# A change to a kernel

A Trainium2 kernel in raw Bass. Each change is traced through the code before it is run; then its result is given, and at the end why.

## The inputs

From the reference program:

~~~python
kernel_name = 'mk_vit_tower_cls_d1_tok_img256_3d28b0'
~~~

The reference program's inputs, by name, type and shape:

~~~text
x: float32 [2, 64, 64, 256]
cls_tok: float32 [1, 1, 256]
L0_tok_qkv_w: float32 [768, 256]
L0_tok_qkv_b: float32 [768]
L0_tok_proj_w: float32 [256, 256]
L0_tok_proj_b: float32 [256]
L0_attn_ke_w1: float32 [256, 256]
L0_attn_ke_b1: float32 [256]
L0_attn_ke_w2: float32 [256, 16]
L0_attn_ke_b2: float32 [16]
L0_attn_qe_w1: float32 [256, 256]
L0_attn_qe_b1: float32 [256]
L0_attn_qe_w2: float32 [256, 16]
L0_attn_qe_b2: float32 [16]
L0_attn_v_w: float32 [256, 256]
L0_attn_v_b: float32 [256]
L0_attn_out_ln_g: float32 [256]
L0_attn_out_ln_b: float32 [256]
L0_attn_out_w: float32 [256, 256]
L0_attn_out_b: float32 [256]
L0_attn_set_weights: float32 [4]
L0_attn_pos_weight: float32 []
L0_attn_gate_w1: float32 [256, 128]
L0_attn_gate_b1: float32 [128]
L0_attn_gate_w2: float32 [128, 1]
L0_attn_gate_b2: float32 [1]
L0_attn_lke_w1: float32 [256, 256]
L0_attn_lke_b1: float32 [256]
L0_attn_lke_w2: float32 [256, 16]
L0_attn_lke_b2: float32 [16]
L0_attn_surprise_scale: float32 []
L0_attn_surprise_bias: float32 []
L0_attn_resonance_scale: float32 []
L0_attn_resonance_threshold: float32 []
L0_attn_ltm_weight: float32 []
L0_attn_pos_freqs: float32 [16]
L0_attn_ltm_binding_mem: complex64 [16, 256]
L0_attn_ltm_count: float32 []
L0_ffn_attention_mask: float32 [8, 1, 1, 4096]
L0_ffn_wr: float32 [256, 1]
L0_ffn_br: float32 [1]
L0_ffn_w1: float32 [256, 1024]
L0_ffn_b1: float32 [1024]
L0_ffn_w2: float32 [1024, 256]
L0_ffn_b2: float32 [256]
~~~

## The kernel

This version passes the check below. Parts that the changes do not touch are left out, as marked.

~~~python
from contextlib import ExitStack
import numpy as np
import concourse.bass as bass
from concourse import mybir
ALU = mybir.AluOpType
ACT = mybir.ActivationFunctionType
AX_X = mybir.AxisListType.X
F32 = mybir.dt.float32
BF16 = mybir.dt.bfloat16
I32 = mybir.dt.int32
P = 128
B, IMG, DIM = 2, 64, 256
KC = DIM // P
WIN, HEADS = 8, 8
HD = DIM // HEADS
WTOK = WIN * WIN
NPAIR = B * IMG * IMG // P
UNIT = 4
NUNIT = NPAIR // UNIT
UTOK = UNIT * P
TPB = IMG * IMG // P
CLS = NPAIR
NT = NPAIR + 1
EPS = 1e-5
SCALE = HD ** -0.5
C_ID, C_TRI, C_STRICT, C_ONES = 0, P, 2 * P, 3 * P
C_COS = 4 * P
C_SIN = C_COS + HD
C_HEAD = C_SIN + HD
C_POS = C_HEAD + 4
C_SEG = C_POS + TPB
NCONST = C_SEG + 8 * TPB
def after(eng, sem, value):
    if not isinstance(value, int) or value > 0:
        eng.wait_ge(sem, value)
def tokenizer(nc, g, x_t, qkv_w_t, proj_w_t):
    with ExitStack() as ctx:
        sb = lambda name, shape, dt=F32: ctx.enter_context(nc.sbuf_tensor(name, shape, dt))
        sem = lambda name: ctx.enter_context(nc.semaphore(name))
# ... lines 40 to 61 left out
        p_ready, pt_copied, out0_copied, out1_copied = sem("p_ready"), sem("pt_copied"), sem("out0_copied"), sem("out1_copied")
        h_copied = sem("h_copied")
        ps_qk, ps_v, ps_tq, ps_sc, ps_pt, ps_av0, ps_av1, ps_proj = g["bank"]
        const, h, raw = g["const"], g["h"], g["raw"]
# ... lines 66 to 69 left out
        LAST = NPAIR
        def live(s, lag):
            return not isinstance(s, int) or 0 <= s - lag < LAST
        def steps(eng, step):
            for s in range(UNIT):
# ... lines 75 to 80 left out
        def o_rows(q, c, pair):
            return o_t[q * HD:(q + 1) * HD, c, :].rearrange("p (r w n) -> p w r n", r=WIN, w=WIN)[:, 2 * pair:2 * pair + 2]
        def o_head(ps, q):
            return ps[q * HD:(q + 1) * HD, :].rearrange("p (w h r n) -> p w h r n", w=2, h=4, r=WIN)[:, :, q]
        def unit_done(s, j):
            return j == 2 and (not isinstance(s, int) or s >= UNIT)
        with nc.Block() as block:
            @block.sync
            def _(sp):
                sp.dma_start(wqkv[:, :, :], qkv_w_t.rearrange("(k p) n -> p k n", p=P)).then_inc(w_loaded, 16)
                sp.dma_start(wproj[:, :, :], proj_w_t.rearrange("(k p) n -> p k n", p=P)).then_inc(w_loaded, 16)
                def load(s, j, u):
                    after(sp, v_ready, s - 3)
                    sp.dma_start(xt[:, j, :, :], x_t[:, u, :, j * P:(j + 1) * P]
                                 .rearrange("(k p) a n -> p k (a n)", p=P)).then_inc(x_loaded[j], 16)
                for j in range(UNIT):
                    sp.dma_start(xt[:, j, :, :], x_t[:, 0:1, j * P:(j + 1) * P]
                                 .rearrange("(k p) a n -> p k (a n)", p=P)).then_inc(x_loaded[j], 16)
                with sp.Fori(1, NUNIT) as u:
                    for j in range(UNIT):
                        sp.wait_ge(v_ready, u * UNIT + j - 3)
                        sp.dma_start(xt[:, j, :, :], x_t[:, bass.ds(u, 1), j * P:(j + 1) * P]
                                     .rearrange("(k p) a n -> p k (a n)", p=P)).then_inc(x_loaded[j], 16)
            @block.tensor
            def _(pe):
                pe.wait_ge(w_loaded, 32)
                def project(u, half):
                    after(pe, h_copied, (u - 1) * 2 + half)
                    for i in range(2):
                        po, tile = ps_proj[:, i * DIM:(i + 1) * DIM], 2 * half + i
                        for k in range(KC):
                            nc.tensor.matmul(po, o_t[:, k, tile * P:(tile + 1) * P], wproj[:, k, :], start=(k == 0), stop=False)
                        t = nc.tensor.matmul(po, ones3[:, :], bias3[:, 3 * DIM:4 * DIM], start=False, stop=True)
                    t.then_inc(proj_ready, 1)
                def step(s, j, u):
                    if live(s, 0):
                        pe.wait_ge(x_loaded[j], u * 16 + 16)
                        after(pe, rope_done, s)
                        for k in range(KC):
                            nc.tensor.matmul(ps_qk[:, :], xt[:, j, k, :], wqkv[:, k, 0:2 * DIM], start=(k == 0), stop=False)
                        nc.tensor.matmul(ps_qk[:, :], ones3[:, :], bias3[:, 0:2 * DIM], start=False, stop=True).then_inc(qk_ready, 1)
                        after(pe, v_copied, s)
                        for k in range(KC):
                            nc.tensor.matmul(ps_v[:, 0:DIM], xt[:, j, k, :], wqkv[:, k, 2 * DIM:3 * DIM], start=(k == 0), stop=False)
                        nc.tensor.matmul(ps_v[:, 0:DIM], ones3[:, :], bias3[:, 2 * DIM:3 * DIM], start=False, stop=True).then_inc(v_ready, 1)
                    if live(s, 1):
                        pe.wait_ge(rope_added, s)
                        after(pe, kblk_done, s - 1)
                        for c in range(4):
                            t = nc.tensor.transpose(ps_tq[:, c * P:(c + 1) * P], qk_rot[:, c * P:(c + 1) * P], ident)
                        t.then_inc(tq_ready, 1)
                    if unit_done(s, j):
                        pe.wait_ge(out0_copied, (u - 1) * UNIT + UNIT)
                        pe.wait_ge(out1_copied, (u - 1) * UNIT + UNIT)
# ... lines 135 to 166 left out
            def _(dve):
                def step(s, j, u):
# ... lines 169 to 203 left out
                    if live(s, 1):
# ... lines 205 to 208 left out
                        nc.vector.reciprocal(sinv[:, :], ssum[:, :]).then_inc(inv_done, 1)
                    if j == 3 and (not isinstance(s, int) or s >= UNIT):
                        dve.wait_ge(h_copied, u * 2)
                        for i in range(UNIT):
                            nc.vector.bn_stats(raw[:, bass.ds(((u - 1) * UNIT + i) * 6, 6)],
                                               h[:, bass.ds(((u - 1) * UNIT + i) * DIM, DIM)])
                steps(dve, step)
                nc.vector.bn_stats(raw[:, CLS * 6:NT * 6], h[:, CLS * DIM:NT * DIM])
            @block.gpsimd
            def _(pool):
                def step(s, j, u):
                    if live(s, 0):
                        pool.wait_ge(rope_done, s + 1)
                        after(pool, tq_ready, s)
                        nc.gpsimd.tensor_tensor(qk_rot[:, :], rope_c[:, :], rope_s[:, :], ALU.add).then_inc(rope_added, 1)
                    if live(s, 1):
                        pool.wait_ge(inv_done, s)
                        nc.gpsimd.tensor_tensor(probs[:, :, :], probs[:, :, :], sinv[:, :].unsqueeze(2).to_broadcast([P, HEADS, WTOK]),
                                                ALU.mult).then_inc(p_ready, 1)
                steps(pool, step)
            @block.scalar
            def _(act):
                def move_h(u, half):
                    act.wait_ge(proj_ready, (u - 1) * 2 + half + 1)
                    nc.scalar.activation(h[:, bass.ds(((u - 1) * 2 + half) * 2 * DIM, 2 * DIM)], ps_proj[:, :], ACT.Copy).then_inc(h_copied, 1)
                def step(s, j, u):
                    if live(s, 0):
                        act.wait_ge(v_ready, s + 1)
                        after(act, av_ready, s - 3)
                        for c in range(KC):
                            for w in range(2):
                                t = nc.scalar.activation(v_half[c * WTOK:(c + 1) * WTOK, j, w, :],
                                                         ps_v[w * WTOK:(w + 1) * WTOK, c * P:(c + 1) * P], ACT.Copy)
                        t.then_inc(v_copied, 1)
                    if live(s, 1):
                        act.wait_ge(tq_ready, s)
                        after(act, sc_ready, s - 1)
                        nc.scalar.activation(q_t[:, :, :], ps_tq[:, 0:2 * P].rearrange("p (k n) -> p k n", k=KC), ACT.Copy).then_inc(qt_copied, 1)
                    if unit_done(s, j):
                        move_h(u, 0)
                    if live(s, 2):
                        act.wait_ge(pt_ready, s - 1)
                        after(act, av_ready, s - 2)
                        nc.scalar.activation(p_t[:, :, :, :], ps_pt[:, :].rearrange("p (c w n) -> p c w n", c=4, w=2), ACT.Copy).then_inc(pt_copied, 1)
                    if live(s, 1):
                        act.wait_ge(sub_done, s)
                        nc.scalar.activation(probs[:, :, :], probs[:, :, :], ACT.Exp, scale=SCALE).then_inc(exp_done, 1)
                    if unit_done(s, j):
                        move_h(u, 1)
                    if live(s, 2):
                        act.wait_ge(av_ready, s - 1)
                        for q in range(4):
                            t = nc.scalar.activation(
                                o_rows(q, 1, (j - 2) % UNIT),
                                o_head(ps_av1, q), ACT.Copy)
                        t.then_inc(out1_copied, 1)
                steps(act, step)
NHID = 7
PLANES, SETS = 16, 4
JOINT = PLANES // SETS
NPH = 2 * (JOINT + PLANES) + PLANES
COL_K, COL_Q, COL_L, COL_G = 0, JOINT + PLANES, 2 * (JOINT + PLANES), NPH
NCOL = NPH + 1
KF = 2 * (JOINT + PLANES)
PF = 2 * PLANES
LT = P - PF
MAGIC = 1.5 * 2.0 ** 23
PI = float(np.float32(np.pi))
def normaliser(nc, g, block_name):
    with ExitStack() as ctx:
        sb = lambda name, shape, dt=F32: ctx.enter_context(nc.sbuf_tensor(name + block_name, shape, dt))
        sem = lambda name: ctx.enter_context(nc.semaphore(name + block_name))
# ... lines 281 to 286 left out
            def _(dve):
                nc.vector.tensor_tensor(mean[:, :], view[:, :, 1], view[:, :, 4], ALU.add)
                nc.vector.tensor_tensor(dif[:, :], view[:, :, 1], view[:, :, 4], ALU.subtract)
                nc.vector.tensor_tensor(var[:, :], view[:, :, 2], view[:, :, 5], ALU.add).then_inc(step_done, 1)
                dve.wait_ge(step_done, 1)
                nc.vector.tensor_scalar(mean[:, :], mean[:, :], 0.5, None, ALU.mult)
                nc.vector.tensor_tensor(dif[:, :], dif[:, :], dif[:, :], ALU.mult)
                nc.vector.tensor_scalar(var[:, :], var[:, :], 1.0 / DIM, EPS, ALU.mult, ALU.add).then_inc(step_done, 1)
                dve.wait_ge(step_done, 2)
                nc.vector.scalar_tensor_tensor(out=var[:, :], in0=dif[:, :], scalar=0.25, in1=var[:, :],
                                               op0=ALU.mult, op1=ALU.add).then_inc(var_ready, 1)
                dve.wait_ge(std_ready, 1)
                nc.vector.reciprocal(rstd[:, :], var[:, :])
            @block.scalar
            def _(act):
                act.wait_ge(var_ready, 1)
                nc.scalar.activation(var[:, :], var[:, :], ACT.Sqrt).then_inc(std_ready, 1)
def encoders(nc, g, a):
    with ExitStack() as ctx:
        sb = lambda name, shape, dt=F32: ctx.enter_context(nc.sbuf_tensor(name, shape, dt))
        sem = lambda name: ctx.enter_context(nc.semaphore(name))
        w1 = sb("enc_w1", [P, KC, NHID * P])
        w2 = sb("enc_w2", [P, NHID, NCOL])
        wv = sb("enc_wv", [P, KC, DIM])
        b1 = sb("enc_b1", [P, NHID])
        b2 = sb("enc_b2", [NCOL, 2])
        xn = sb("xn", [P, UNIT, DIM])
        xn_t = sb("xn_t", [P, KC, UTOK])
        hid = sb("hid", [P, NHID, UTOK])
        ph_t = sb("ph_t", [P, UTOK])
        w_loaded, b2_ready = sem("enc_w_loaded"), sem("b2_ready")
        xn_ready, xt_ready, xt0_copied, xt1_copied = sem("xn_ready"), sem("xt_ready"), sem("xt0_copied"), sem("xt1_copied")
        hid_ready, gelu_done, v_ready, v_copied = sem("hid_ready"), sem("gelu_done"), sem("ev_ready"), sem("ev_copied")
        l2_ready, tanh_done, pht_ready, ph_copied = sem("l2_ready"), sem("tanh_done"), sem("pht_ready"), sem("ph_copied")
        ps_t0, ps_t1, ps_v, ps_l2, ps_ph = g["bank"][0:5]
        ring = g["bank"][5:8]
        h, V, th, mean, rstd, ident = g["h"], g["V"], g["th"], g["mean"], g["rstd"], g["const"][:, C_ID:C_ID + P]
        ones3, bias3 = g["ones3"], g["bias3"]
        def tiles(u):
            return 1 if isinstance(u, int) and u == NUNIT else UNIT
        with nc.Block() as block:
            @block.sync
            def _(sp):
                for dst, src in ((w1[:, :, :], a["enc_w1"].rearrange("(k p) n -> p k n", p=P)),
                                 (wv[:, :, :], a["enc_wv"].rearrange("(k p) n -> p k n", p=P)),
                                 (w2[:, :, :], a["enc_w2"].rearrange("(c p) n -> p c n", p=P)),
                                 (b1[:, :], a["enc_b1"]), (b2[:, :], a["enc_b2"])):
                    sp.dma_start(dst, src).then_inc(w_loaded, 16)
            @block.vector
            def _(dve):
                nc.vector.memset(ph_t[:, :], 0.0).then_inc(b2_ready, 1)
                dve.wait_ge(w_loaded, 5 * 16)
                nc.vector.tensor_scalar(b2[:, 0:1], b2[:, 0:1], b2[:, 1:2], None, ALU.mult).then_inc(b2_ready, 1)
                def normalise(u):
                    after(dve, xt_ready, u)
                    for i in range(tiles(u)):
                        t = u * UNIT + i
                        n = nc.vector.tensor_scalar(xn[:, i, :], h[:, bass.ds(t * DIM, DIM)], mean[:, bass.ds(t, 1)],
                                                    rstd[:, bass.ds(t, 1)], ALU.subtract, ALU.mult)
                    n.then_inc(xn_ready, 1)
                def copy_xt(u):
                    dve.wait_ge(xt_ready, u + 1)
                    after(dve, v_ready, 2 * u)
                    n = tiles(u) * P
                    nc.vector.tensor_copy(xn_t[:, 1, 0:n], ps_t1[:, 0:n]).then_inc(xt1_copied, 1)
                def unit(u):
                    last = isinstance(u, int) and u > NUNIT
                    if isinstance(u, int) and u == 0:
                        normalise(u)
                        copy_xt(u)
                    if not last and not (isinstance(u, int) and u == NUNIT):
                        normalise(u + 1)
                    if not last:
                        for half in range(2 if tiles(u) > 1 else 1):
                            dve.wait_ge(v_ready, 2 * u + half + 1)
                            n = 2 * DIM if tiles(u) > 1 else DIM
                            nc.vector.tensor_copy(V[:, bass.ds((u * UNIT + 2 * half) * DIM, n)], ps_v[:, 0:n]).then_inc(v_copied, 1)
                    if not last and not (isinstance(u, int) and u == NUNIT):
                        copy_xt(u + 1)
                    if not (isinstance(u, int) and u == 0):
                        dve.wait_ge(pht_ready, u)
                        m = tiles(u - 1)
                        nc.vector.tensor_copy(th[:, bass.ds((u - 1) * UNIT * NCOL, m * NCOL)].rearrange("p (i n) -> p i n", n=NCOL),
                                              ps_ph[:, 0:m * P].rearrange("p (i n) -> p i n", n=P)[:, :, 0:NCOL]).then_inc(ph_copied, 1)
                unit(0)
                with dve.Fori(1, NUNIT - 1) as u:
                    unit(u)
                unit(NUNIT - 1)
                unit(NUNIT)
                unit(NUNIT + 1)
            @block.scalar
            def _(act):
                def copy_xt(u):
                    act.wait_ge(xt_ready, u + 1)
                    after(act, v_ready, 2 * u)
                    n = tiles(u) * P
                    nc.scalar.activation(xn_t[:, 0, 0:n], ps_t0[:, 0:n], ACT.Copy).then_inc(xt0_copied, 1)
                def unit(u):
                    n = tiles(u) * P
                    for c in range(NHID):
                        act.wait_ge(hid_ready, u * NHID + c + 1)
                        if c == 0:
                            after(act, l2_ready, u)
                        nc.scalar.activation(hid[:, c, 0:n], ring[c % 3][:, 0:n], ACT.Gelu, bias=b1[:, c:c + 1]).then_inc(gelu_done, 1)
                    if not (isinstance(u, int) and u == NUNIT):
                        copy_xt(u + 1)
                    act.wait_ge(l2_ready, u + 1)
                    after(act, pht_ready, u)
                    nc.scalar.activation(ph_t[0:NCOL, 0:n], ps_l2[0:NCOL, 0:n], ACT.Tanh, bias=b2[:, 0:1], scale=b2[:, 1:2]).then_inc(tanh_done, 1)
                act.wait_ge(w_loaded, 5 * 16)
                act.wait_ge(b2_ready, 2)
                copy_xt(0)
                unit(0)
                with act.Fori(1, NUNIT - 1) as u:
                    unit(u)
                unit(NUNIT - 1)
                unit(NUNIT)
            @block.tensor
            def _(pe):
                pe.wait_ge(w_loaded, 5 * 16)
                def turn(u):
                    pe.wait_ge(xn_ready, u + 1)
                    after(pe, xt0_copied, u)
                    after(pe, xt1_copied, u)
                    for k, dst in enumerate((ps_t0, ps_t1)):
                        for i in range(tiles(u)):
                            t = nc.tensor.transpose(dst[:, i * P:(i + 1) * P], xn[:, i, k * P:(k + 1) * P], ident)
                    t.then_inc(xt_ready, 1)
                def turn_phases(u):
                    pe.wait_ge(tanh_done, u + 1)
                    after(pe, ph_copied, u)
                    for i in range(tiles(u)):
                        t = nc.tensor.transpose(ps_ph[:, i * P:(i + 1) * P], ph_t[:, i * P:(i + 1) * P], ident)
                    t.then_inc(pht_ready, 1)
                def unit(u):
                    n = tiles(u) * P
                    pe.wait_ge(xt0_copied, u + 1)
                    pe.wait_ge(xt1_copied, u + 1)
                    for c in range(NHID):
                        if c == 0 or c > 2:
                            after(pe, gelu_done, u * NHID + (c - 2 if c else 0))
                        for k in range(KC):
                            t = nc.tensor.matmul(ring[c % 3][:, 0:n], w1[:, k, c * P:(c + 1) * P], xn_t[:, k, 0:n], start=(k == 0), stop=(k == KC - 1))
                        t.then_inc(hid_ready, 1)
                    if not (isinstance(u, int) and u == NUNIT):
                        turn(u + 1)
                    if not (isinstance(u, int) and u == 0):
                        turn_phases(u - 1)
                    for half in range(2 if tiles(u) > 1 else 1):
                        after(pe, v_copied, 2 * u + half)
                        for i in range(2 if tiles(u) > 1 else 1):
                            i0 = (2 * half + i) * P
                            for k in range(KC):
                                nc.tensor.matmul(ps_v[:, i * DIM:(i + 1) * DIM], xn_t[:, k, i0:i0 + P], wv[:, k, :], start=(k == 0), stop=False)
                            t = nc.tensor.matmul(ps_v[:, i * DIM:(i + 1) * DIM], ones3[:, :], bias3[:, 4 * DIM:5 * DIM], start=False, stop=True)
                        t.then_inc(v_ready, 1)
                    after(pe, tanh_done, u)
                    for c in range(NHID):
                        pe.wait_ge(gelu_done, u * NHID + c + 1)
                        t = nc.tensor.matmul(ps_l2[0:NCOL, 0:n], w2[:, c, :], hid[:, c, 0:n], start=(c == 0), stop=(c == NHID - 1))
                    t.then_inc(l2_ready, 1)
                turn(0)
                unit(0)
                with pe.Fori(1, NUNIT - 1) as u:
                    unit(u)
                unit(NUNIT - 1)
                unit(NUNIT)
                turn_phases(NUNIT)
PI_IN = 3.1415925
TWO_PI = float(np.float32(2 * np.pi))
# ... lines 457 to 460 left out
NBIAS = 7 * DIM
def prologue(nc, g, a):
    with ExitStack() as ctx:
        sb = lambda name, shape, dt=F32: ctx.enter_context(nc.sbuf_tensor(name, shape, dt))
        sem = lambda name: ctx.enter_context(nc.semaphore(name))
# ... lines 466 to 478 left out
        with nc.Block() as block:
            @block.sync
            def _(sp):
                sp.dma_start(const[:, :], a["const"]).then_inc(loaded, 16)
                sp.dma_start(row[:, :], a["bias"]).then_inc(loaded, 16)
                sp.dma_start(scal[:, :], a["scal"].to_broadcast([P, NSCAL])).then_inc(loaded, 16)
                sp.dma_start(g["h"][:, CLS * DIM:NT * DIM], a["cls"].to_broadcast([P, DIM])).then_inc(loaded, 16)
                sp.dma_start(wout[:, :, :], a["out_w"].rearrange("(k p) n -> p k n", p=P)).then_inc(wout_loaded, 16)
                sp.dma_start(lng[:, :], a["ln_g"]).then_inc(wout_loaded, 16)
                sp.dma_start(lnb[:, :], a["ln_b"]).then_inc(wout_loaded, 16)
                sp.dma_start(ltm[LT:P, :], a["ltm"]).then_inc(ltm_loaded, 16)
                sp.wait_ge(bias_ready, 1)
                sp.dma_start(g["bias3"][:, :], parts[:, :, :]).then_inc(bias_sent, 16)
                sp.wait_ge(bias_sent, 16)
            @block.tensor
            def _(pe):
                pe.wait_ge(wout_loaded, 48)
                pe.wait_ge(loaded, 64)
                for k in range(KC):
                    m = nc.tensor.matmul(ps[0:1, 0:DIM], lnb[:, k:k + 1], wout[:, k, :], start=(k == 0), stop=(k == KC - 1))
                m.then_inc(shift_ready, 1)
            @block.vector
            def _(dve):
                count = [0]
                def done(ins):
                    count[0] += 1
                    ins.then_inc(step_done, 1)
                    dve.wait_ge(step_done, count[0])
                V = nc.vector
# ... lines 508 to 561 left out
            def _(act):
                act.wait_ge(arguments_ready, 1)
                p3 = ph[:, :].rearrange("p (t f) -> p t f", f=PLANES)
                n3 = turns[:, :].rearrange("p (t f) -> p t f", f=PLANES)
                nc.scalar.activation(sc["setw"], sc["setw"], ACT.Exp, accum_out=t[:, 1:2]).then_inc(act_done, 1)
                nc.scalar.activation(sc["posw"], sc["posw"], ACT.Tanh).then_inc(act_done, 1)
                nc.scalar.activation(sc["ltmw"], sc["ltmw"], ACT.Tanh).then_inc(act_done, 1)
                nc.scalar.activation(post[:, 0:TPB, 1, :], p3, ACT.Sin).then_inc(act_done, 1)
                nc.scalar.activation(post[:, 0:TPB, 0, :], n3, ACT.Sin, bias=g["half_pi"][:, :], scale=-1.0).then_inc(act_done, 1)
                nc.scalar.activation(posn[:, :], posn[:, :], ACT.Sqrt).then_inc(act_done, 1)
                nc.scalar.activation(sc["count"], sc["count"], ACT.Sqrt).then_inc(act_done, 1)
def phasors(nc, g):
    with ExitStack() as ctx:
        sb = lambda name, shape, dt=F32: ctx.enter_context(nc.sbuf_tensor(name, shape, dt))
        sem = lambda name: ctx.enter_context(nc.semaphore(name))
        th, trig, wg, gg, sc, const, rpos = g["th"], g["trig"], g["wg"], g["gg"], g["sc"], g["const"], g["rpos"]
        t3 = th[:, :].rearrange("p (t n) -> p t n", n=NCOL)
        NJ = B * 2 * JOINT * TPB
        turn = sb("turn", [P, NT, 2, JOINT])
# ... lines 581 to 589 left out
        with nc.Block() as block:
            @block.vector
            def _(dve):
                count = [0]
                V = nc.vector
# ... lines 595 to 598 left out
                def sets(c, s):
                    return t3[:, :, c + JOINT + s * JOINT:c + JOINT + (s + 1) * JOINT]
# ... lines 601 to 618 left out
                dve.wait_ge(sums_ready, 1)
                half = 2 * JOINT * TPB
                for b in range(B):
                    n = V.tensor_tensor_scan(tot[:, b * half:(b + 1) * half], const[:, C_SEG:C_SEG + half],
                                             ps_tot[:, b * half:(b + 1) * half], 0.0, ALU.mult, ALU.add)
                done(n)
                done(V.tensor_tensor(tot[:, :], tot[:, :], ps_tot[:, :], ALU.subtract))
# ... lines 626 to 654 left out
            def _(act):
                act.wait_ge(joint_ready, 1)
                nc.scalar.activation(trig[:, :, 1, :], t3[:, :, 0:NPH], ACT.Sin, scale=PI_IN).then_inc(sin_done, 1)
                act.wait_ge(abs_done, 1)
                nc.scalar.activation(trig[:, :, 0, :], t3[:, :, 0:NPH], ACT.Sin, bias=g["half_pi"][:, :], scale=-PI).then_inc(trig_ready, 1)
                act.wait_ge(trig_ready, 1)
                nc.scalar.activation(g["jcls"][:, :].rearrange("p (c f) -> p c f", c=2), trig[:, CLS, :, 0:JOINT], ACT.Copy).then_inc(trig_ready, 1)
                act.wait_ge(square_ready, 1)
                nc.scalar.activation(pr[1][:, :, :, :], pr[0][:, :, :, :], ACT.Sqrt).then_inc(root_ready, 1)
                act.wait_ge(arg_ready, 1)
                nc.scalar.activation(mag[:, :], mag[:, :], ACT.Tanh).then_inc(surprise_ready, 1)
                act.wait_ge(arg2_ready, 1)
                nc.scalar.activation(mag[:, :], mag[:, :], ACT.Tanh).then_inc(gate_ready, 1)
            @block.tensor
            def _(pe):
                pe.wait_ge(trig_ready, 2)
                for b in range(B):
                    for c in range(2):
                        keys = trig[:, b * TPB:(b + 1) * TPB, c, COL_K:COL_K + JOINT].rearrange("p t f -> p f t")
                        at = (b * 2 + c) * JOINT * TPB
                        for dst, col in ((ps_pre, C_STRICT), (ps_tot, C_ONES)):
                            n = nc.tensor.matmul(dst[:, at:at + JOINT * TPB], const[:, col:col + P], keys, start=True, stop=True)
                n.then_inc(sums_ready, 1)
def retrieval(nc, g):
    with ExitStack() as ctx:
        sb = lambda name, shape, dt=F32: ctx.enter_context(nc.sbuf_tensor(name, shape, dt))
        sem = lambda name: ctx.enter_context(nc.semaphore(name))
# ... lines 682 to 689 left out
        kq_ready, kqt_ready, kqt_copied, query_scaled = sem("kq_ready"), sem("kqt_ready"), sem("kqt_copied"), sem("query_scaled")
        s_ready, masked_ready, o_ready, state_ready, state_copied = sem("s_ready"), sem("masked_ready"), sem("o_ready"), sem("state_ready"), sem("state_copied")
        raw_done, agg_done, std_done, rstd_done, y_ready = sem("raw_done"), sem("agg_done"), sem("std_done"), sem("rstd_done"), sem("y_ready")
        yt_ready, yt_copied, w_ready, h_done, cls_kept = sem("yt_ready"), sem("yt_copied"), sem("w_ready"), sem("h_done"), sem("cls_kept")
        ps_kq, ps_s, ps_o0, ps_o1, ps_state, ps_yt, ps_w = g["bank"][0:7]
        ps_o = (ps_o0, ps_o1)
        LAGS = 4
        STATES = TPB + 1
        def order(eng, step):
            for s in range(1 + LAGS):
                step(0, CLS, s, 1, None, s % 4)
            with eng.Fori(0, B) as b:
                for s in range(LAGS):
                    step(1 + b * TPB, b * TPB, s, TPB, b, s % 4)
                with eng.Fori(LAGS // 4, TPB // 4) as r:
                    for i in range(4):
                        step(1 + b * TPB, b * TPB, r * 4 + i, TPB, b, i)
                for s in range(TPB, TPB + LAGS):
                    step(1 + b * TPB, b * TPB, s, TPB, b, s % 4)
        def live(s, lag, n):
            return not isinstance(s, int) or 0 <= s - lag < n
        def two_before(no, t):
            return no if isinstance(t, int) and t == 0 else no - 1
        with nc.Block() as block:
            @block.gpsimd
            def _(pool):
                def wide(column):
                    return column.unsqueeze(2).to_broadcast([P, 2, KF // 2])
                def step(n0, t0, s, n, b, q):
                    if live(s, 0, n):
                        no, t = n0 + s, t0 + s
                        tile = trig[:, bass.ds(t, 1), :, :].rearrange("p a c f -> p (a c) f")
                        pos = post[:, bass.ds(TPB if b is None else s, 1), :, :].rearrange("p a c f -> p (a c f)")
                        if isinstance(s, int) and s == 0:
                            after(pool, o_ready, no)
                            if b is not None:
                                pool.wait_ge(cls_kept, 2)
                        else:
                            after(pool, o_ready, no - 2)
                        fk = kq[:, q, 0, 0:KF].rearrange("p (c f) -> p c f", c=2)
                        fq = kq[:, q, 1, 0:KF].rearrange("p (c f) -> p c f", c=2)
                        nc.gpsimd.tensor_tensor(fq, tile[:, :, COL_Q:COL_Q + KF // 2], wide(gg[:, 0, bass.ds(t, 1)]), ALU.mult).then_inc(query_scaled, 1)
                        nc.gpsimd.tensor_tensor(fk, tile[:, :, COL_K:COL_K + KF // 2], wide(wg[:, bass.ds(t, 1)]), ALU.mult)
                        nc.gpsimd.tensor_copy(kq[:, q, 0, KF:KF + PF], pos)
                        nc.gpsimd.tensor_tensor(kq[:, q, 1, KF:KF + PF], pos, gg[:, 1, bass.ds(t, 1)].to_broadcast([P, PF]), ALU.mult)
                        nc.gpsimd.tensor_copy(kq[:, q, 1, LT:P].rearrange("p (c f) -> p c f", c=2), tile[:, :, COL_L:COL_L + PLANES])
                        pool.wait_ge(query_scaled, no + 1)
                        nc.gpsimd.tensor_tensor(fq, fq, sc["wtab"].unsqueeze(1).to_broadcast([P, 2, KF // 2]), ALU.mult).then_inc(kq_ready, 1)
                order(pool, step)
            @block.tensor
            def _(pe):
                def step(n0, t0, s, n, b, q):
                    m = q % 2
                    if live(s, 0, n):
                        no = n0 + s
                        pe.wait_ge(kq_ready, no + 1)
                        after(pe, kqt_copied, no)
                        nc.tensor.transpose(ps_kq[:, 0:P], kq[:, q, 0, :], ident)
                        nc.tensor.transpose(ps_kq[:, P:2 * P], kq[:, q, 1, :], ident).then_inc(kqt_ready, 1)
                    if b is not None and isinstance(s, int) and s == 2:
                        pe.wait_ge(cls_kept, 2)
                        pe.wait_ge(state_copied, b * STATES)
                        nc.tensor.matmul(ps_state[0:LT, 0:DIM], kcls[0:1, 0:LT], vcls[:, :], start=True, stop=False,
                                         skip_group_check=True).then_inc(state_ready, 1)
                    if live(s, 2, n):
                        no, t = n0 + s - 2, s - 2
                        v = V[:, bass.ds((t0 + t) * DIM, DIM)]
                        pe.wait_ge(masked_ready, no + 1)
                        after(pe, y_ready, two_before(no, t))
                        nc.tensor.matmul(ps_o[m][:, 0:DIM], masked[:, m, :], v, start=True, stop=False)
                        if b is not None:
                            pe.wait_ge(state_copied, b * STATES + t + 1)
                        nc.tensor.matmul(ps_o[m][:, 0:DIM], kq_t[:, m, 1, :], st[:, m if b is not None else 1, :],
                                         start=False, stop=True).then_inc(o_ready, 1)
                        if b is not None:
                            nc.tensor.matmul(ps_state[0:LT, 0:DIM], kq[:, (q - 2) % 4, 0, 0:LT], v, start=False, stop=False,
                                             skip_group_check=True).then_inc(state_ready, 1)
                    if live(s, 1, n):
                        no = n0 + s - 1
                        pe.wait_ge(kqt_copied, no + 1)
                        after(pe, masked_ready, no)
                        nc.tensor.matmul(ps_s[:, 0:P], kq_t[:, 1 - m, 0, :], kq_t[:, 1 - m, 1, :], start=True, stop=True).then_inc(s_ready, 1)
                    if live(s, 3, n):
                        no = n0 + s - 3
                        pe.wait_ge(y_ready, no + 1)
                        after(pe, yt_copied, no)
                        for k in range(KC):
                            x = nc.tensor.transpose(ps_yt[:, k * P:(k + 1) * P], y[:, 1 - m, k * P:(k + 1) * P], ident)
                        x.then_inc(yt_ready, 1)
                    if live(s, 4, n):
                        no = n0 + s - 4
                        pe.wait_ge(yt_copied, no + 1)
                        after(pe, h_done, no)
                        for k in range(KC):
                            nc.tensor.matmul(ps_w[:, 0:DIM], y_t[:, m, k, :], wout[:, k, :], start=(k == 0), stop=False)
                        nc.tensor.matmul(ps_w[:, 0:DIM], ones3[:, :], bias3[:, 5 * DIM:6 * DIM], start=False, stop=True).then_inc(w_ready, 1)
                order(pe, step)
            @block.scalar
            def _(act):
                def step(n0, t0, s, n, b, q):
                    m = q % 2
                    if b is not None and isinstance(s, int) and s == 2:
                        act.wait_ge(state_ready, b * STATES + 1)
                        nc.scalar.activation(st[0:LT, 0, :], ps_state[0:LT, 0:DIM], ACT.Copy).then_inc(state_copied, 1)
                    if live(s, 0, n):
                        no = n0 + s
                        act.wait_ge(kqt_ready, no + 1)
                        after(act, o_ready, two_before(no, s))
                        nc.scalar.activation(kq_t[:, m, :, :], ps_kq[:, 0:2 * P].rearrange("p (c n) -> p c n", c=2), ACT.Copy).then_inc(kqt_copied, 1)
                    if live(s, 2, n):
                        no, t = n0 + s - 2, s - 2
                        if b is not None:
                            act.wait_ge(state_ready, b * STATES + t + 2)
                            nc.scalar.activation(st[0:LT, 1 - m, :], ps_state[0:LT, 0:DIM], ACT.Copy).then_inc(state_copied, 1)
                        act.wait_ge(agg_done, no + 1)
                        after(act, rstd_done, two_before(no, t))
                        nc.scalar.activation(ln_std[:, m:m + 1], ln_agg[:, m, 1:2], ACT.Sqrt, bias=g["eps"][:, :]).then_inc(std_done, 1)
                    if live(s, 3, n):
                        no, t = n0 + s - 3, s - 3
                        act.wait_ge(yt_ready, no + 1)
                        after(act, w_ready, two_before(no, t))
                        nc.scalar.activation(y_t[:, 1 - m, :, :], ps_yt[:, 0:DIM].rearrange("p (k n) -> p k n", k=KC), ACT.Copy).then_inc(yt_copied, 1)
                order(act, step)
            @block.vector
            def _(dve):
                def step(n0, t0, s, n, b, q):
                    m = q % 2
                    if b is None and s == 0:
                        dve.wait_ge(kq_ready, 1)
                        nc.vector.tensor_copy(kcls[:, :], kq[0:1, 0, 0, :]).then_inc(cls_kept, 1)
                        nc.vector.tensor_copy(vcls[:, :], V[0:1, CLS * DIM:NT * DIM]).then_inc(cls_kept, 1)
                    if live(s, 2, n):
                        no, t = n0 + s - 2, s - 2
                        dve.wait_ge(o_ready, no + 1)
                        nc.vector.bn_stats(ln_raw[:, m, :], ps_o[m][:, 0:DIM]).then_inc(raw_done, 1)
                        after(dve, y_ready, two_before(no, t))
                        dve.wait_ge(raw_done, no + 1)
                    if live(s, 1, n):
                        no, t = n0 + s - 1, s - 1
                        dve.wait_ge(s_ready, no + 1)
                        after(dve, o_ready, two_before(no, t))
                        mask = ident if b is None else const[:, C_TRI:C_TRI + P]
                        nc.vector.tensor_tensor(masked[:, 1 - m, :], ps_s[:, 0:P], mask, ALU.mult).then_inc(masked_ready, 1)
                    if live(s, 3, n):
                        no = n0 + s - 3
                        dve.wait_ge(std_done, no + 1)
                        nc.vector.reciprocal(ln_rstd[:, 1 - m:2 - m], ln_std[:, 1 - m:2 - m]).then_inc(rstd_done, 1)
                        dve.wait_ge(rstd_done, no + 1)
                        after(dve, yt_ready, two_before(no, s - 3))
                        nc.vector.tensor_scalar(y[:, 1 - m, :], ps_o[1 - m][:, 0:DIM], ln_agg[:, 1 - m, 0:1], ln_rstd[:, 1 - m:2 - m],
                                                ALU.subtract, ALU.mult).then_inc(y_ready, 1)
                    if live(s, 2, n):
                        nc.vector.bn_aggr(ln_agg[:, m, :], ln_raw[:, m, :]).then_inc(agg_done, 1)
                    if live(s, 4, n):
                        no, t = n0 + s - 4, t0 + s - 4
                        dve.wait_ge(w_ready, no + 1)
                        tile = h[:, bass.ds(t * DIM, DIM)]
                        nc.vector.tensor_tensor(tile, ps_w[:, 0:DIM], tile, ALU.add).then_inc(h_done, 1)
                        dve.wait_ge(h_done, no + 1)
                        nc.vector.bn_stats(raw[:, bass.ds(t * 6, 6)], tile)
                order(dve, step)
ROUTED = (IMG * IMG + 1) // 2 - 1
FH = 4 * DIM
FC = FH // P
DIGIT, ROUNDS = 4, 8
NCAND = 2 ** DIGIT - 1
COLS = TPB + 1
def router(nc, g, a):
    with ExitStack() as ctx:
        sb = lambda name, shape, dt=F32: ctx.enter_context(nc.sbuf_tensor(name, shape, dt))
        sem = lambda name: ctx.enter_context(nc.semaphore(name))
# ... lines 861 to 877 left out
        with nc.Block() as block:
            @block.sync
            def _(sp):
                sp.dma_start(wr[:, :], a["ffn_wr"].to_broadcast([P, DIM + 1])).then_inc(wr_loaded, 16)
                sp.dma_start(digits[:, :, :], a["digits"].to_broadcast([P, ROUNDS * NCAND])
                             .rearrange("p (r n) -> p r n", r=ROUNDS)).then_inc(wr_loaded, 16)
                sp.dma_start(g["ffn_w1"][:, :, :], a["ffn_w1"].rearrange("(k p) n -> p k n", p=P)).then_inc(wr_loaded, 16)
                sp.dma_start(g["ffn_w2"][:, :, :], a["ffn_w2"].rearrange("(k p) n -> p k n", p=P)).then_inc(wr_loaded, 16)
                sp.dma_start(g["ffn_b1"][:, :], a["ffn_b1"]).then_inc(wr_loaded, 16)
                sp.wait_ge(wr_loaded, 80)
            @block.vector
            def _(dve):
                dve.wait_ge(wr_loaded, 80)
                V = nc.vector
# ... lines 892 to 896 left out
                def weigh(t, i, no):
                    tile = h[:, bass.ds(t * DIM, DIM)]
                    V.tensor_scalar(xn[:, i, :], tile, mean[:, bass.ds(t, 1)], rstd[:, bass.ds(t, 1)], ALU.subtract, ALU.mult).then_inc(xn_ready, 1)
                    dve.wait_ge(xn_ready, no + 1)
                    V.tensor_tensor_reduce(prod[:, :], xn[:, i, :], wr[:, 0:DIM], 1.0, 0.0, ALU.mult, ALU.add, wslot[:, i:i + 1]).then_inc(w_done, 1)
                    dve.wait_ge(w_done, no + 1)
                    V.tensor_copy(tok_w[:, bass.ds(t, 1)], wslot[:, i:i + 1])
                with dve.Fori(0, NPAIR // 2) as r:
                    for i in range(2):
# ... lines 906 to 955 left out
            def _(pe):
                for r in range(ROUNDS):
                    pe.wait_ge(sums_wanted, r + 1)
                    nc.tensor.matmul(ps[:, 0:B * NCAND], ones, cnt[:, :, :].rearrange("p b n -> p (b n)"), start=True, stop=True).then_inc(sums_ready, 1)
                pe.wait_ge(sums_wanted, ROUNDS + 1)
                eqs = eq[:, :, :].rearrange("p b t -> p (b t)")
                nc.tensor.matmul(ps_rank[:, 0:B * COLS], tri, eqs, start=True, stop=True)
                nc.tensor.matmul(ps_cols[:, 0:B * COLS], ones, eqs, start=True, stop=True)
                nc.tensor.matmul(ps[:, 0:B], ones, ngt[:, :], start=True, stop=True).then_inc(sums_ready, 1)
def feed_forward(nc, g, a, out):
    with ExitStack() as ctx:
        sb = lambda name, shape, dt=F32: ctx.enter_context(nc.sbuf_tensor(name, shape, dt))
        sem = lambda name: ctx.enter_context(nc.semaphore(name))
# ... lines 969 to 980 left out
        HC = UNIT // 2
        is_cls = lambda u: isinstance(u, int) and u == NUNIT
        tiles = lambda u: 1 if is_cls(u) else UNIT
        first = lambda u: isinstance(u, int) and u == 0
        def order(eng, unit):
            unit(0, 0)
# ... lines 987 to 993 left out
        with nc.Block() as block:
            @block.sync
            def _(sp):
                rows = out.rearrange("b t d -> (b t) d")
                seq = IMG * IMG + 1
                for b in range(B):
                    with sp.Fori(0, NUNIT // B // 2) as r:
                        for i in range(2):
                            sp.wait_ge(res_ready, (b * (NUNIT // B) + r * 2 + i + 1) * HC)
                            sp.dma_start(rows[bass.ds(b * seq + 1 + (r * 2 + i) * UTOK, UTOK), :].rearrange("(i p) d -> p i d", p=P),
                                         res[:, i, :, :]).then_inc(stored[i], 16)
                for b in range(B):
                    sp.wait_ge(res_ready, NUNIT * HC + b + 1)
                    sp.dma_start(rows[b * seq:b * seq + 1, :], res[0:1, 0, b, :]).then_inc(stored[0], 16)
                sp.wait_ge(stored[0], 16 * (NUNIT // 2 + B))
                sp.wait_ge(stored[1], 16 * (NUNIT // 2))
            @block.vector
            def _(dve):
                def normalise(u):
                    after(dve, xt_ready, u)
                    after(dve, base_done, u)
                    for i in range(tiles(u)):
                        t = u * UNIT + i
                        n = nc.vector.tensor_scalar(xn[:, i, :], h[:, bass.ds(t * DIM, DIM)], mean[:, bass.ds(t, 1)],
                                                    rstd[:, bass.ds(t, 1)], ALU.subtract, ALU.mult)
                    n.then_inc(xn_ready, 1)
                def copy_xt(u):
                    dve.wait_ge(xt_ready, u + 1)
                    after(dve, hid_ready, u * FC)
                    n = tiles(u) * P
                    nc.vector.tensor_copy(xn_t[:, 1, 0:n], ps_t1[:, 0:n]).then_inc(xt1_copied, 1)
                def combine(u, m):
                    for c in range(1 if is_cls(u) else HC):
                        dve.wait_ge(y_ready, u * HC + c + 1)
                        dve.wait_ge(base_done, u + 1)
                        if not (isinstance(u, int) and u < 2):
                            dve.wait_ge(stored[m], 16 * ((u - m) // 2) if isinstance(u, int) else (u - m) * 8)
                        for i in range(2):
                            t = NPAIR + i if is_cls(u) else u * UNIT + 2 * c + i
                            src = 0 if is_cls(u) else i
                            base = h[:, CLS * DIM:NT * DIM] if is_cls(u) else h[:, bass.ds(t * DIM, DIM)]
                            k = nc.vector.scalar_tensor_tensor(out=res[:, m, 2 * c + i, :], in0=ps_y[c][:, src * DIM:(src + 1) * DIM],
                                                               scalar=sw[:, bass.ds(t, 1)], in1=base, op0=ALU.mult, op1=ALU.add)
                            if is_cls(u):
                                k.then_inc(res_ready, 1)
                        if not is_cls(u):
                            k.then_inc(res_ready, 1)
                def unit(u, m):
                    if first(u):
                        normalise(u)
                        copy_xt(u)
                    if not is_cls(u):
                        normalise(u + 1)
                        copy_xt(u + 1)
                    combine(u, m)
                order(dve, unit)
            @block.gpsimd
            def _(pool):
                def unit(u, m):
                    pool.wait_ge(xn_ready, u + 1)
                    for i in range(tiles(u)):
                        tile = h[:, bass.ds((u * UNIT + i) * DIM, DIM)]
                        n = nc.gpsimd.tensor_tensor(tile, tile, xn[:, i, :], ALU.add)
                    n.then_inc(base_done, 1)
                order(pool, unit)
            @block.scalar
            def _(act):
                def copy_xt(u):
                    act.wait_ge(xt_ready, u + 1)
                    after(act, hid_ready, u * FC)
                    n = tiles(u) * P
                    nc.scalar.activation(xn_t[:, 0, 0:n], ps_t0[:, 0:n], ACT.Copy).then_inc(xt0_copied, 1)
                def unit(u, m):
                    n = tiles(u) * P
                    if first(u):
                        copy_xt(u)
                    for c in range(FC):
                        act.wait_ge(hid_ready, u * FC + c + 1)
                        if c == 0:
                            after(act, y_ready, u * HC)
                        nc.scalar.activation(hid[:, c, 0:n], ring[c % 3][:, 0:n], ACT.Gelu_apprx_tanh, bias=b1[:, c:c + 1]).then_inc(gelu_done, 1)
                    if not is_cls(u):
                        copy_xt(u + 1)
                order(act, unit)
            @block.tensor
            def _(pe):
                def turn(u):
                    pe.wait_ge(xn_ready, u + 1)
                    after(pe, xt0_copied, u)
                    after(pe, xt1_copied, u)
                    for k, dst in enumerate((ps_t0, ps_t1)):
                        for i in range(tiles(u)):
                            t = nc.tensor.transpose(dst[:, i * P:(i + 1) * P], xn[:, i, k * P:(k + 1) * P], ident)
                    t.then_inc(xt_ready, 1)
                def unit(u, m):
                    n = tiles(u) * P
                    if first(u):
                        turn(u)
                    pe.wait_ge(xt0_copied, u + 1)
                    pe.wait_ge(xt1_copied, u + 1)
                    for c in range(FC):
                        if c == 0 or c > 2:
                            after(pe, gelu_done, u * FC + (c - 2 if c else 0))
                        for k in range(KC):
                            t = nc.tensor.matmul(ring[c % 3][:, 0:n], w1[:, k, c * P:(c + 1) * P], xn_t[:, k, 0:n], start=(k == 0), stop=(k == KC - 1))
                        t.then_inc(hid_ready, 1)
                    if not is_cls(u):
                        turn(u + 1)
                    for c in range(1 if is_cls(u) else HC):
                        pe.wait_ge(gelu_done, (u + 1) * FC)
                        after(pe, res_ready, (u - 1) * HC + c + 1)
                        for i in range(1 if is_cls(u) else 2):
                            i0 = (2 * c + i) * P
                            for k in range(FC):
                                nc.tensor.matmul(ps_y[c][:, i * DIM:(i + 1) * DIM], hid[:, k, i0:i0 + P], w2[:, k, :], start=(k == 0), stop=False)
                            t = nc.tensor.matmul(ps_y[c][:, i * DIM:(i + 1) * DIM], ones3[:, :], bias3[:, 6 * DIM:7 * DIM], start=False, stop=True)
                        t.then_inc(y_ready, 1)
                order(pe, unit)
def constants():
# ... lines 1113 to 1117 left out
    c[:, C_ONES:C_ONES + P] = 1
    half = HD // 2
    inv_freq = (1.0 / 10000.0 ** (np.arange(0, half, 2, dtype=np.float32) / half)).astype(np.float32)
    row, col = (p % WTOK) // WIN, p % WIN
    ang = np.concatenate([row[:, None] * inv_freq, col[:, None] * inv_freq], 1).astype(np.float32)
# ... lines 1123 to 1132 left out
def program(nc, a, out):
    with ExitStack() as ctx:
        sb = lambda name, shape, dt=F32: ctx.enter_context(nc.sbuf_tensor(name, shape, dt))
        g = {"bank": [ctx.enter_context(nc.psum_tensor(f"bank{i}", [P, 512], F32)) for i in range(8)]}
# ... lines 1137 to 1150 left out
        with ExitStack() as mid:
            sm = lambda name, shape, dt=F32: mid.enter_context(nc.sbuf_tensor(name, shape, dt))
# ... lines 1153 to 1161 left out
            with ExitStack() as late:
                g["V"] = late.enter_context(nc.sbuf_tensor("V", [P, NT * DIM], F32))
                g["th"] = late.enter_context(nc.sbuf_tensor("th", [P, NT * NCOL], F32))
                encoders(nc, g, a)
                g["trig"] = late.enter_context(nc.sbuf_tensor("trig", [P, NT, 2, NPH], F32))
# ... lines 1167 to 1172 left out
def columns(v):
    return v.reshape(-1, P).T
def kernel(**inputs):
# ... lines 1176 to 1179 left out
    mem = i["attn_ltm_binding_mem"]
    w2 = np.zeros((NHID * P, NCOL), np.float32)
    b2 = np.zeros((NCOL, 2), np.float32)
    b2[:, 1] = 1.0
    b2[COL_G, 1] = 0.5
# ... lines 1185 to 1218 left out
    a = {k: nc.dram_tensor(f"in_{k}", v.shape, mybir.dt.from_np(v.dtype), kind="ExternalInput").ap() for k, v in arrays.items()}
    out = nc.dram_tensor("out", [B, IMG * IMG + 1, DIM], F32, kind="ExternalOutput").ap()
# ... lines 1221 to 1224 left out
~~~

## The check

Each version is built for the chip and then run in the instruction-level simulator with its race detector on. The run must end, and the outputs must be finite and agree with the reference within bounds. A version can fail by a data race, a semaphore race, a deadlock, NaN or inf, wrong values, a read of memory that it has not written, or a refusal by the build. The simulator fills memory that was never written with NaN and refuses most reads of bytes that still belong to an earlier tile.

## Change 1, to the kernel above

~~~diff
--- before.py
+++ after.py
@@ -105,7 +105,8 @@
             def _(pe):
                 pe.wait_ge(w_loaded, 32)
                 def project(u, half):
-                    after(pe, h_copied, (u - 1) * 2 + half)
+                    if half:
+                        pe.wait_ge(h_copied, (u - 1) * 2 + half)
                     for i in range(2):
                         po, tile = ps_proj[:, i * DIM:(i + 1) * DIM], 2 * half + i
                         for k in range(KC):
@@ -356,6 +357,11 @@
                         copy_xt(u)
                     if not last and not (isinstance(u, int) and u == NUNIT):
                         normalise(u + 1)
+                    if not (isinstance(u, int) and u == 0):
+                        dve.wait_ge(pht_ready, u)
+                        m = tiles(u - 1)
+                        nc.vector.tensor_copy(th[:, bass.ds((u - 1) * UNIT * NCOL, m * NCOL)].rearrange("p (i n) -> p i n", n=NCOL),
+                                              ps_ph[:, 0:m * P].rearrange("p (i n) -> p i n", n=P)[:, :, 0:NCOL]).then_inc(ph_copied, 1)
                     if not last:
                         for half in range(2 if tiles(u) > 1 else 1):
                             dve.wait_ge(v_ready, 2 * u + half + 1)
@@ -363,11 +369,6 @@
                             nc.vector.tensor_copy(V[:, bass.ds((u * UNIT + 2 * half) * DIM, n)], ps_v[:, 0:n]).then_inc(v_copied, 1)
                     if not last and not (isinstance(u, int) and u == NUNIT):
                         copy_xt(u + 1)
-                    if not (isinstance(u, int) and u == 0):
-                        dve.wait_ge(pht_ready, u)
-                        m = tiles(u - 1)
-                        nc.vector.tensor_copy(th[:, bass.ds((u - 1) * UNIT * NCOL, m * NCOL)].rearrange("p (i n) -> p i n", n=NCOL),
-                                              ps_ph[:, 0:m * P].rearrange("p (i n) -> p i n", n=P)[:, :, 0:NCOL]).then_inc(ph_copied, 1)
                 unit(0)
                 with dve.Fori(1, NUNIT - 1) as u:
                     unit(u)
@@ -414,7 +415,8 @@
                     t.then_inc(xt_ready, 1)
                 def turn_phases(u):
                     pe.wait_ge(tanh_done, u + 1)
-                    after(pe, ph_copied, u)
+                    if isinstance(u, int):
+                        after(pe, ph_copied, u)
                     for i in range(tiles(u)):
                         t = nc.tensor.transpose(ps_ph[:, i * P:(i + 1) * P], ph_t[:, i * P:(i + 1) * P], ident)
                     t.then_inc(pht_ready, 1)
@@ -724,8 +726,8 @@
                             after(pool, o_ready, no)
                             if b is not None:
                                 pool.wait_ge(cls_kept, 2)
-                        else:
-                            after(pool, o_ready, no - 2)
+                        elif not (isinstance(s, int) and s < 3):
+                            pool.wait_ge(o_ready, no - 2)
                         fk = kq[:, q, 0, 0:KF].rearrange("p (c f) -> p c f", c=2)
                         fq = kq[:, q, 1, 0:KF].rearrange("p (c f) -> p c f", c=2)
                         nc.gpsimd.tensor_tensor(fq, tile[:, :, COL_Q:COL_Q + KF // 2], wide(gg[:, 0, bass.ds(t, 1)]), ALU.mult).then_inc(query_scaled, 1)
@@ -748,7 +750,7 @@
                         nc.tensor.transpose(ps_kq[:, P:2 * P], kq[:, q, 1, :], ident).then_inc(kqt_ready, 1)
                     if b is not None and isinstance(s, int) and s == 2:
                         pe.wait_ge(cls_kept, 2)
-                        pe.wait_ge(state_copied, b * STATES)
+                        pe.wait_ge(yt_copied, n0)
                         nc.tensor.matmul(ps_state[0:LT, 0:DIM], kcls[0:1, 0:LT], vcls[:, :], start=True, stop=False,
                                          skip_group_check=True).then_inc(state_ready, 1)
                     if live(s, 2, n):
~~~

### Trace

1. The hunks, in order:
   - `project`: the `h_copied` wait before writing bank `ps_proj` stays only for `half` 1.
   - Encoders, vector queue: the copy `ps_ph` → `th` (`pht_ready`, `ph_copied`) moves ahead of the `V` copies and `copy_xt(u + 1)`.
   - `turn_phases`: the `ph_copied` wait before writing `ps_ph` goes for a loop index.
   - Retrieval, Pool queue: the `o_ready` wait before refilling a `kq` slot goes for `s` of 1 and 2.
   - Retrieval, tensor queue: before the `start=True` write of `ps_state`, `state_copied >= b*STATES` becomes `yt_copied >= n0`.

2. `project(u, 0)` overwrites `ps_proj`, last read by `move_h(u-1, 1)`. Can it overtake that read? The printed guard at `j == 2` is `pe.wait_ge(out1_copied, (u - 1) * UNIT + UNIT)`, that is 4u. The scalar queue makes one `out1_copied` increment per step from s=2, so 4u is reached at step 4u+1. `move_h(u-1, 1)` sits at step 4u-2, ahead of that step's own out1 copy.
   - u=1: no earlier unit.
   - u=2: 8 arrives at step 9; the old read is at step 6.
   - u=16: 64 arrives at step 65; the read is at step 62.

   The Trainium skill's PSUM page makes the ScalarE queue strict FIFO, and engine-attached increments fire on completion, so the read is over. The call to `project` lies in left-out lines; the guard belongs to `unit_done`, the same condition as `move_h`. For `half` 1 the value (u-1)*2+1 is at least 1 and unchanged. This closes on the `out1_copied` wait, subject to that unseen call position.

3. Does the moved phase copy deadlock? Vector unit u now runs `normalise(u+1)`, waits `pht_ready >= u`, then takes `V`. Tensor unit u runs the hidden matmuls, `turn(u + 1)`, `turn_phases(u - 1)`, and only then the value matmuls. So `pht_ready` u is produced before `v_ready` 2u+1 and needs none of unit u's `V` copies.
   - u=1: `turn(2)` needs `xn_ready` 3, from `normalise(2)`, which precedes the new wait. `turn_phases(0)` needs `tanh_done` 1, for which `l2_ready` 1 was issued in tensor unit 0.
   - u=8: `tanh_done` 8 follows `l2_ready` 8 and `pht_ready` 7, both from earlier tensor units.
   - u=16: `turn_phases(15)` runs before the single value group.
   - u=17: only the phase copy remains, with m=`tiles(16)`=1; the trailing `turn_phases(16)` raises `pht_ready` to 17.

   Hidden matmuls of unit u need gelu releases and both xt copies; those vector copies are in unit u-1. No cycle exists. The copied ranges are unchanged.

4. Does the missing `ph_copied` wait expose `ps_ph`? In loop trip u, `turn_phases(u-1)` overwrites what vector unit u-1 copies for phase unit u-2. Tensor unit u opens with `pe.wait_ge(xt1_copied, u + 1)`. That increment is `copy_xt(u)`, issued in vector unit u-1 after the moved phase copy.
   - u=1: no prior phase.
   - u=2: `xt1_copied` 3 comes after phase copy 0.
   - u=14: value 15 comes after phase copy 12.

   VectorE is strict FIFO, and the next operation starts only when the pipe empties, so the PSUM read is complete. The skill's warning about same-engine read-after-write concerns stale data, not this read-before-overwrite. Integer calls 14, 15 and 16 keep their wait. The new position of the copy is what lets the `xt1_copied` wait cover the removed one.

5. Pool at s=1 and 2: may `kq` slots 1 and 2 still have readers? At s=0 the same queue waited `o_ready >= n0`, stronger than the old n0-1 and equal to n0. The previous batch's users of slots 1 and 2 are tiles 29 and 30; their state matmuls precede tile 31's `o_ready` matmul, and matmuls complete in order. Slot 3's last state matmul follows that increment, but s=3 waits n0+1, whose matmul is later. At s=4, n0+2 covers tile 0's state matmul. The class batch has only s=0 live. No gap.

6. `ps_state` reset: for b=0, n0=1 and no state copy exists; the class tile supplies `yt_copied` 1. For b=1, n0=33. State copies number 1+32=33, the last at scalar step s=33. `yt_copied` 33 comes at s=34, later on the same FIFO queue, so the bank has been read. Tensor step s=35 already waited `yt_copied` 33 through `no + 1`, so no hang follows. Later accumulations keep `state_copied >= b*STATES+t+1`.

7. Every removed wait is implied by a printed one. The riskiest access is the loop write of `ps_ph`, closed by `pe.wait_ge(xt1_copied, u + 1)` with the moved copy; next is `ps_proj`, resting partly on an unseen call position. The forecast is a pass.

Verdict before the run: it passes the check (chance of passing: 93 in 100).

### Result

The version passed the check.

## Why change 1 passed

A near version failed with a data race:

~~~text
PsumBankConflict: PSUM bank conflict (core 0): PE WRITE(bank4) and the earlier DVE READ(bank4) both use PSUM bank 4, partitions 0-31, and nothing orders them: the earlier instruction is DVE instruction #1083 and engine PE is only synchronized with DVE instructions through #1082.
Prior Instruction I-1318 : DVE TensorCopy wait:S[pht_ready]>=16 out=[dt.float32@th_set+3420:[[3705, 128], [1, 228]]] in=[dt.float32@bank4_set:[[512, 128], [128, 4], [1, 57]]] 
[cut]
~~~

From that version to this one:

~~~diff
--- before.py
+++ after.py
@@ -319,5 +319,5 @@
         xn_ready, xt_ready, xt0_copied, xt1_copied = sem("xn_ready"), sem("xt_ready"), sem("xt0_copied"), sem("xt1_copied")
         hid_ready, gelu_done, v_ready, v_copied = sem("hid_ready"), sem("gelu_done"), sem("ev_ready"), sem("ev_copied")
-        l2_ready, tanh_done, pht_ready = sem("l2_ready"), sem("tanh_done"), sem("pht_ready")
+        l2_ready, tanh_done, pht_ready, ph_copied = sem("l2_ready"), sem("tanh_done"), sem("pht_ready"), sem("ph_copied")
         ps_t0, ps_t1, ps_v, ps_l2, ps_ph = g["bank"][0:5]
         ring = g["bank"][5:8]
@@ -362,5 +362,5 @@
                         m = tiles(u - 1)
                         nc.vector.tensor_copy(th[:, bass.ds((u - 1) * UNIT * NCOL, m * NCOL)].rearrange("p (i n) -> p i n", n=NCOL),
-                                              ps_ph[:, 0:m * P].rearrange("p (i n) -> p i n", n=P)[:, :, 0:NCOL])
+                                              ps_ph[:, 0:m * P].rearrange("p (i n) -> p i n", n=P)[:, :, 0:NCOL]).then_inc(ph_copied, 1)
                     if not last:
                         for half in range(2 if tiles(u) > 1 else 1):
@@ -416,4 +416,6 @@
                 def turn_phases(u):
                     pe.wait_ge(tanh_done, u + 1)
+                    if isinstance(u, int):
+                        after(pe, ph_copied, u)
                     for i in range(tiles(u)):
                         t = nc.tensor.transpose(ps_ph[:, i * P:(i + 1) * P], ph_t[:, i * P:(i + 1) * P], ident)
~~~

The weakest place is the tail of the encoders' `ps_ph` (bank 4). In the loop, `pe.wait_ge(xt1_copied, u + 1)` covers the missing wait: `copy_xt(u)` sits in vector unit u-1, after the moved copy of phase u-2.

After unit 16 no further `copy_xt` exists. The trailing `turn_phases(NUNIT)` overwrites phase 15, which vector unit 16 copies after `pht_ready` 16. `tanh_done` 17 comes from the scalar queue, and the value matmuls of unit 16 wait only for `v_copied` 32, raised in vector unit 15. Only `after(pe, ph_copied, u)`, kept for integer u, orders this pair, at 16.

The near version had no `ph_copied` at all. Its message names that copy: `wait:S[pht_ready]>=16`, and `th_set+3420` is 15·4·57. PE is ordered only through the DVE instruction just before it. The three differing pieces declare the semaphore, raise it and wait on it.

The deciding rule, from the message and the Trainium skill's PSUM page, is that accesses by two engines to one bank and quadrant must be ordered. The page says hardware does not arbitrate such a collision; the near version on a chip is not run.

The trace in hindsight. Step 4 decided it: loop writes are covered by `xt1_copied`, and "Integer calls 14, 15 and 16 keep their wait". It did not say that call 16 is the one with no other guard.

Step 4 also overstates: "the next operation starts only when the pipe empties". The Trainium skill's VectorE page adds that a next operation that is not held starts earlier. FIFO order, with two `V` copies and the waits before `copy_xt`, carries the argument instead.

The recounts in steps 2, 3, 5 and 6 hold: 64 at step 65, `pht_ready` 17, tiles 29 to 31, and 33 state copies. Step 2 leaned on the left-out call of `project`; the pass settles that doubt for the simulator.

To carry over. When a bank's release wait is dropped inside a loop because another semaphore implies it, check the calls after the loop too: the last unit may lack the later increment that did the implying.
